# Two masked graph-attention layers over 4096 nodes with residual adds

A Trainium2 kernel in raw Bass, and a series of changes to it. Each change is traced through the code, then its result is given.

Each layer normalises `x_sb` on the Vector and Scalar engines, turns it on the Tensor engine and projects it in eight chunks of 512 columns through `norm_and_project`. The first layer walks 32 strips of 128 rows: the Tensor engine makes scores, the Vector engine adds the adjacency mask and splits the exponentials into bfloat16 halves, the Scalar engine takes the exponentials, and the Tensor engine transposes the result and multiplies it by V. Beside this the GpSimd engine makes `mask_bytes`, which are turned on the Tensor engine, shifted into `mask_words` and stored to `mask_dram`. The second layer reads a flag and takes either `fast`, which uses the stored mask, or `general`, which is a softmax with its maximum. Counting semaphores order all engines, and several buffers come in pairs chosen by the strip's parity.

## The inputs

The reference program's inputs, by name, type and shape:

~~~text
x: float32 [4096, 128]
adj: int32 [4096, 4096]
L0_gnn_Wq: float32 [128, 128]
L0_gnn_bq: float32 [128]
L0_gnn_Wk: float32 [128, 128]
L0_gnn_bk: float32 [128]
L0_gnn_Wv: float32 [128, 128]
L0_gnn_bv: float32 [128]
L1_gnn_W: float32 [128, 128]
L1_gnn_a: float32 [256, 1]
~~~

## The kernel

This version passes the check below. Parts that the changes do not touch are left out, as marked.

~~~python
from contextlib import ExitStack
import concourse.bass as bass
from concourse import mybir
DT = mybir.dt
F32, F32R, BF16, FP8, I32, U32, U8 = DT.float32, DT.float32r, DT.bfloat16, DT.float8e4, DT.int32, DT.uint32, DT.uint8
ALU = mybir.AluOpType
ACT = mybir.ActivationFunctionType
AX = mybir.AxisListType
N = 4096
D = 128
T = N // D
NC = T // 4
PART = 1024
NP = N // PART
NEG = -9000000000000000.0
LEAK = 0.01
EPS = 1e-5
LOWEST = -3.4028235e38
BYTE = 8
SAFE = 40.0
class Steps:
    def __init__(self, eng, sem, base=0):
        self.eng, self.sem, self.base, self.n = eng, sem, base, 0
    def mark(self, ins):
        self.n += 1
        ins.then_inc(self.sem, 1)
    def wait(self):
        self.eng.wait_ge(self.sem, self.base + self.n)
    def do(self, ins):
        self.mark(ins)
        self.wait()
def wait(eng, sem, value):
    if not isinstance(value, int) or value > 0:
        eng.wait_ge(sem, value)
def low_half(words):
    return words.bitcast(BF16)[:, 0::2]
def high_half(words):
    return words.bitcast(BF16)[:, 1::2]
def norm_and_project(nc, tag, ident, x_sb, stat, xc, sq, hT, weights, jobs, before=None, sems=None):
    sems = {} if sems is None else sems
    def sem(name):
        sems[name] = ctx.enter_context(nc.semaphore(f"{tag}_{name}"))
        return sems[name]
    with ExitStack() as ctx:
# ... lines 45 to 49 left out
        pt = [ctx.enter_context(nc.psum_tensor(f"{tag}_pt{i}", [D, 512], F32)) for i in range(2)]
        pp = [ctx.enter_context(nc.psum_tensor(f"{tag}_pp{i}", [D, 512], F32)) for i in range(2)]
# ... lines 52 to 54 left out
        if "sync" in weights:
            @block.sync
            def _(sp):
                weights["sync"](sp)
        if "gpsimd" in weights:
            @block.gpsimd
            def _(pool):
                weights["gpsimd"](pool)
        @block.scalar
        def _(act):
            if "scalar" in weights:
                weights["scalar"](act)
            for c in range(NC):
                act.wait_ge(centred, c + 1)
                nc.scalar.activation(sq[:, 4 * c:4 * c + 4, :], xc[:, 4 * c:4 * c + 4, :],
                                     ACT.Square).then_inc(squared, 1)
            act.wait_ge(var_ready, 1)
            nc.scalar.activation(stat[:, 2, :], stat[:, 1, :], ACT.Sqrt).then_inc(root_ready, 1)
            def hT_out(c):
                act.wait_ge(transposed, c + 1)
                nc.scalar.activation(hT[:, 512 * c:512 * c + 512], pt[c % 2][:], ACT.Copy).then_inc(hT_ready, 1)
            hT_out(0)
            for n, (job, c) in enumerate(order):
                if n % len(jobs) == 0 and c + 1 < NC:
                    hT_out(c + 1)
                act.wait_ge(product, n + 1)
                job[1](pp[n % 2], c).then_inc(high_out, 1)
            if "scalar_end" in weights:
                weights["scalar_end"](act)
        @block.vector
        def _(dve):
            steps = Steps(dve, own)
            if "vector" in weights:
                weights["vector"](dve, steps)
            for c in range(NC):
                if before:
                    dve.wait_ge(before[c], 16)
                xs = x3[:, 4 * c:4 * c + 4, :]
                m = stat[:, 0, 4 * c:4 * c + 4]
                steps.do(nc.vector.tensor_reduce(out=m, in_=xs, axis=AX.X, op=ALU.add))
                steps.do(nc.vector.tensor_scalar(m, m, 1.0 / D, None, ALU.mult))
                nc.vector.tensor_tensor(xc[:, 4 * c:4 * c + 4, :], xs, m.unsqueeze(2).to_broadcast([D, 4, D]),
                                        ALU.subtract).then_inc(centred, 1)
            for c in range(NC):
                dve.wait_ge(squared, c + 1)
                last = nc.vector.tensor_reduce(out=stat[:, 1, 4 * c:4 * c + 4], in_=sq[:, 4 * c:4 * c + 4, :],
                                               axis=AX.X, op=ALU.add)
            steps.do(last)
            nc.vector.tensor_scalar(stat[:, 1, :], stat[:, 1, :], 1.0 / D, EPS, ALU.mult, ALU.add).then_inc(var_ready, 1)
            if "vector_late" in weights:
                weights["vector_late"](dve, steps)
            dve.wait_ge(root_ready, 1)
            steps.do(nc.vector.reciprocal(stat[:, 3, :], stat[:, 2, :]))
            for c in range(NC):
                xs = xc[:, 4 * c:4 * c + 4, :]
                r = stat[:, 3, 4 * c:4 * c + 4].unsqueeze(2).to_broadcast([D, 4, D])
                nc.vector.scalar_tensor_tensor(out=xs, in0=xs, scalar=0.0, in1=r,
                                               op0=ALU.max, op1=ALU.mult).then_inc(h_ready, 1)
            for n, (job, c) in enumerate(order):
                dve.wait_ge(high_out, n + 1)
                job[2](pp[n % 2], c).then_inc(product_read, 1)
            if "vector_end" in weights:
                weights["vector_end"](dve, steps)
        @block.tensor
        def _(pe):
            weights["tensor"](pe)
            def to_hT(c):
                pe.wait_ge(h_ready, c + 1)
                if c >= 2:
                    pe.wait_ge(hT_ready, c - 1)
                for b in range(4):
                    last = nc.tensor.transpose(pt[c % 2][:, D * b:D * b + D], xc[:, 4 * c + b, :], ident[:])
                last.then_inc(transposed, 1)
            to_hT(0)
            for n, (job, c) in enumerate(order):
                if n % len(jobs) == 0:
                    if c + 1 < NC:
                        to_hT(c + 1)
                    pe.wait_ge(hT_ready, c + 1)
                if n >= 2:
                    pe.wait_ge(product_read, n - 1)
                job[0](pp[n % 2], c).then_inc(product, 1)
            if "tensor_end" in weights:
                weights["tensor_end"](pe)
def build(nc, x, adj, wq, bq, wk, bk, wv, bv, w1, a1, out):
# ... lines 140 to 142 left out
    mask_dram = nc.dram_tensor("mask_words_dram", (NC, 4, D, NC, D), U32).ap()
    with ExitStack() as whole:
        def sb(ctx, name, shape, dt):
            return ctx.enter_context(nc.sbuf_tensor(name, shape, dt))
        def pb(ctx, name, shape, dt=F32):
            return ctx.enter_context(nc.psum_tensor(name, shape, dt))
        def sem(name):
            return whole.enter_context(nc.semaphore(name))
# ... lines 151 to 158 left out
        bv_row = sb(whole, "bv_row", [1, D], F32)
        x_sb = sb(whole, "x_sb", [D, T, D], F32)
        stat = sb(whole, "stat", [D, 4, T], F32)
        row_max = sb(whole, "row_max", [D, 4, NP], F32)
        neg_max = sb(whole, "neg_max", [D, 4], F32)
        row_sum = sb(whole, "row_sum", [D, 4, NP], F32)
        pool_gate = sb(whole, "pool_gate", [D, 5], F32)
        gate = sb(whole, "gate", [D, 4 * NP], F32)
        inv_sum = sb(whole, "inv_sum", [D, 2], F32)
        const_ready, loaded, x_in = sem("const_ready"), sem("weights_loaded"), [sem(f"x_in{c}") for c in range(NC)]
        turn_done, turn_read = sem("weight_turned"), sem("turned_copied")
        scaled = sem("wq_scaled")
        with ExitStack() as first:
# ... lines 172 to 176 left out
            with ExitStack() as c1:
# ... lines 178 to 180 left out
                pw = pb(c1, "pw", [D, 512])
                def load_x(sp):
                    for c in range(NC):
                        sp.dma_start(x_sb[:, 4 * c:4 * c + 4, :], x_tiles[c]).then_inc(x_in[c], 16)
                def constants(pool):
                    pool.memset(ones_row[:], 1.0).then_inc(const_ready, 1)
                    pool.memset(ident[:], 0.0).then_inc(const_ready, 1)
                    pool.wait_ge(const_ready, 2)
                    pool.affine_select(out=ident[:], in_=ident[:], compare_op=ALU.not_equal, fill=1.0, base=0,
                                       pattern=[[-1, D]], channel_multiplier=1).then_inc(const_ready, 1)
# ... lines 191 to 214 left out
                def cols(c):
                    return slice(512 * c, 512 * c + 512)
                def by_tile(ps):
                    return ps[:].rearrange("p (t f) -> p t f", f=D)
# ... lines 219 to 250 left out
            q_ready, s_ready, masked = sem("q_strip_ready"), sem("scores_ready"), sem("scores_masked")
            max_ready, exp_done, split_done = sem("max_ready"), sem("exp_done"), sem("split_done")
            t_done, pT_ready, pv_done = sem("p_transposed"), sem("pT_ready"), sem("pv_done")
            acc_out, att_ready, att_exp_ready, epi_done = (
                sem("acc_out"), sem("att_ready"), sem("att_exp_ready"), sem("epilogue_done"))
            own = sem("vector_steps")
            gate_ready = sem("pool_gate_ready")
            bytes_ready, m_turned, m_words, m_stored = (
                sem("mask_bytes_ready"), sem("mask_turned"), sem("mask_words_ready"), sem("mask_stored"))
            STEPS = 5
            with ExitStack() as c2:
                scores = [sb(c2, f"scores{i}", [D, N], F32) for i in range(2)]
                mask = sb(c2, "mask_neg", [D, N], BF16)
# ... lines 264 to 267 left out
                att = sb(c2, "att", [D, D], F32)
                att_exp = sb(c2, "att_exp", [D, D], F32)
                att_elu = sb(c2, "att_elu", [D, D], F32)
                ps_s = [pb(c2, f"ps_s{i}", [D, PART]) for i in range(2)]
                ps_t = [pb(c2, f"ps_t{i}", [D, 512]) for i in range(2)]
                ps_a = pb(c2, "ps_acc", [D, 2, D])
                mask_bytes = [sb(c2, f"mask_bytes{i}", [D, N], U8) for i in range(2)]
                mask_words = sb(c2, "mask_words", [D, NC, D], U32)
                ps_m = pb(c2, "ps_mask", [D, 512])
                block = c2.enter_context(nc.Block())
                def all_periods(eng, period):
                    for b in range(4):
                        period(0, b, True)
                    with eng.Fori(1, NC - 1) as c:
                        for b in range(4):
                            period(c, b, True)
                    for b in range(4):
                        period(NC - 1, b, b < 3)
                @block.sync
                def _(sp):
                    def load(c, b):
                        wait(sp, mask_ready, 4 * c + b - 1)
                        wait(sp, bytes_ready, 4 * c + b - 1)
                        sp.dma_start(adj_sb[b % 2][:], adj_tiles[c, b]).then_inc(adj_in[b % 2], 16)
                    def store(c, b):
                        sp.wait_ge(m_words, 2 * (4 * c + b) + 2)
                        sp.dma_start(mask_dram[c, b], mask_words[:]).then_inc(m_stored, 16)
                    load(0, 0)
                    load(0, 1)
                    load(0, 2)
                    store(0, 0)
                    load(0, 3)
                    store(0, 1)
                    with sp.Fori(1, NC) as c:
                        for b in range(4):
                            load(c, b)
                            store(c - 1 if b < 2 else c, (b + 2) % 4)
                    store(NC - 1, 2)
                    store(NC - 1, 3)
                    sp.wait_ge(m_stored, 16 * T)
                @block.gpsimd
                def _(pool):
                    nc.gpsimd.memset(pool_gate[:, 0:1], 0.0).then_inc(gate_ready, 1)
                    pool.wait_ge(gate_ready, 1)
                    def make_bytes(c, b):
                        s = 4 * c + b
                        pool.wait_ge(adj_in[b % 2], 32 * c + 16 * (b // 2 + 1))
                        wait(pool, m_turned, 2 * s - 2)
                        if not isinstance(s, int):
                            nc.gpsimd.tensor_tensor(pool_gate[:, 1 + b:2 + b], pool_gate[:, 0:1], pool_gate[:, 0:1], ALU.add)
                        nc.gpsimd.tensor_scalar(mask_bytes[b % 2][:], adj_sb[b % 2][:], 0.0, None, ALU.is_gt).then_inc(bytes_ready, 1)
                    for b in range(4):
                        make_bytes(0, b)
                    with pool.Fori(1, NC) as c:
                        for b in range(4):
                            make_bytes(c, b)
                @block.scalar
                def _(act):
                    def copy_q(t, par, n):
                        src = bass.ds(t * D, D) if not isinstance(t, int) else slice(t * D, t * D + D)
                        nc.scalar.activation(q_strip[par][:, 0, :], q_hi[:, src], ACT.Copy).then_inc(q_ready, 1)
                        nc.scalar.activation(q_strip[par][:, 1, :], q_lo[:, src], ACT.Copy).then_inc(q_ready, 1)
                    def exps(n, bn, k):
                        if k == 0:
                            act.wait_ge(max_ready, n + 1)
                        sc = scores[bn % 2][:, PART * k:PART * k + PART]
                        nc.scalar.activation(sc, sc, ACT.Exp, bias=neg_max[:, bn:bn + 1],
                                             accum_out=row_sum[:, bn, k:k + 1]).then_inc(exp_done, 1)
                    def copy_pT(s, j):
                        act.wait_ge(t_done, 8 * s + j + 1)
                        wait(act, pv_done, 8 * s + j - 3)
                        nc.scalar.activation(pT[j % 4][:], ps_t[j % 2][:], ACT.Copy).then_inc(pT_ready, 1)
                    def acc_copy(s):
                        act.wait_ge(pv_done, 8 * s + 8)
                        wait(act, att_ready, s)
                        nc.scalar.activation(acc_sb[:], ps_a[:], ACT.Copy).then_inc(acc_out, 1)
                    def elu_exp(s):
                        act.wait_ge(att_ready, s + 1)
                        wait(act, epi_done, s)
                        nc.scalar.activation(att_exp[:], att[:], ACT.Exp).then_inc(att_exp_ready, 1)
                    copy_q(0, 0, 0)
# ... lines 349 to 371 left out
                def _(dve):
                    def make_mask(c, b, s):
                        dve.wait_ge(adj_in[b % 2], 16 * (s // 2 + 1) if isinstance(s, int) else 32 * c + 16 * (b // 2 + 1))
                        src = adj_sb[b % 2][:].rearrange("p (c w b) -> p c b w", w=D, b=4)
                        nc.vector.tensor_scalar(mask[:].rearrange("p (c b w) -> p c b w", w=D, b=4), src,
                                                0.0, NEG, ALU.is_le, ALU.mult).then_inc(mask_ready, 1)
                    def add_mask(n, bn, between=None):
                        dve.wait_ge(mask_ready, n + 1)
                        wait(dve, t_done, 8 * n - 8)
                        for k in range(NP):
                            dve.wait_ge(s_ready, 4 * n + k + 1)
                            nc.vector.memset(gate[:, NP * bn + k:NP * bn + k + 1], 0.0)
                            part = slice(PART * k, PART * k + PART)
                            nc.vector.tensor_tensor_reduce(
                                out=scores[bn % 2][:, part], in0=ps_s[k % 2][:], in1=mask[:, part], scale=1.0,
                                scalar=LOWEST, op0=ALU.add, op1=ALU.max, accum_out=row_max[:, bn, k:k + 1]).then_inc(masked, 1)
                            if between and k == 2:
                                between()
                        dve.wait_ge(masked, 4 * n + 4)
                        nc.vector.tensor_reduce(out=neg_max[:, bn:bn + 1], in_=row_max[:, bn, :], axis=AX.X,
                                                op=ALU.max, negate=True).then_inc(max_ready, 1)
                    def split(n, bn):
                        for k in range(NP):
                            dve.wait_ge(exp_done, 4 * n + k + 1)
                            sc = scores[bn % 2][:, PART * k:PART * k + PART]
                            nc.vector.tensor_tensor(low_half(sc), sc, high_half(sc), ALU.subtract).then_inc(split_done, 1)
                    def normalise(s, b):
                        steps = Steps(dve, own, STEPS * s)
                        steps.do(nc.vector.tensor_reduce(out=inv_sum[:, 0:1], in_=row_sum[:, b, :], axis=AX.X, op=ALU.add))
                        steps.do(nc.vector.reciprocal(inv_sum[:, 1:2], inv_sum[:, 0:1]))
                        dve.wait_ge(acc_out, s + 1)
                        wait(dve, att_exp_ready, s)
                        steps.do(nc.vector.tensor_tensor(acc_sb[:, 0, :], acc_sb[:, 0, :], acc_sb[:, 1, :], ALU.add))
                        nc.vector.tensor_scalar(att[:], acc_sb[:, 0, :], inv_sum[:, 1:2], None, ALU.mult).then_inc(att_ready, 1)
                        return steps
                    def add_elu(s, steps):
                        dve.wait_ge(att_exp_ready, s + 1)
                        steps.do(nc.vector.tensor_scalar(att_exp[:], att_exp[:], 1.0, -1.0, ALU.min, ALU.add))
                        steps.do(nc.vector.scalar_tensor_tensor(out=att_elu[:], in0=att[:], scalar=0.0, in1=att_exp[:],
                                                                op0=ALU.max, op1=ALU.add))
                        xs = x_sb[:, s, :] if isinstance(s, int) else x_sb[:, bass.ds(s, 1), :].rearrange("p o f -> p (o f)")
                        nc.vector.tensor_tensor(xs, xs, att_elu[:], ALU.add).then_inc(epi_done, 1)
                    def mask_out(s, h):
                        dve.wait_ge(m_turned, 2 * s + h + 1)
                        if h == 0:
                            wait(dve, m_stored, 16 * s)
                        nc.vector.tensor_scalar(mask_words[:, 4 * h:4 * h + 4, :], ps_m[:].bitcast(U32).rearrange("p (c i) -> p c i", i=D),
                                                3, None, ALU.logical_shift_left).then_inc(m_words, 1)
                    make_mask(0, 0, 0)
                    add_mask(0, 0)
                    split(0, 0)
                    make_mask(0, 1, 1)
                    def period(c, b, more):
                        s, bn = 4 * c + b, (b + 1) % 4
                        first = isinstance(c, int) and c == 0 and b == 0
                        if more:
                            add_mask(s + 1, bn, lambda: mask_out(s, 0))
                        else:
                            mask_out(s, 0)
                        mask_out(s, 1)
                        if not first:
                            steps = normalise(s - 1, (b + 3) % 4)
                        if more:
                            split(s + 1, bn)
                            if not (isinstance(c, int) and c == NC - 1 and b >= 2):
                                dve.wait_ge(masked, 4 * s + 8)
                                make_mask(c + (b + 2) // 4, (b + 2) % 4, s + 2)
                        if not first:
                            add_elu(s - 1, steps)
                    all_periods(dve, period)
                    steps = normalise(T - 1, 3)
                    add_elu(T - 1, steps)
                @block.tensor
                def _(pe):
                    def make_scores(n, bn, k):
                        if k == 0:
                            pe.wait_ge(q_ready, 2 * n + 2)
                        wait(pe, masked, 4 * n + k - 1)
                        q = q_strip[bn % 2]
                        for h in range(2):
                            col = slice(PART * k + 512 * h, PART * k + 512 * h + 512)
                            o = ps_s[k % 2][:, 512 * h:512 * h + 512]
                            nc.tensor.matmul(o, q[:, 0, :], k_hi[:, col], start=True, stop=False)
                            nc.tensor.matmul(o, q[:, 0, :], k_lo[:, col], start=False, stop=False)
                            last = nc.tensor.matmul(o, q[:, 1, :], k_hi[:, col], start=False, stop=True)
                        last.then_inc(s_ready, 1)
                    def transpose(s, b, j):
                        if j % 2 == 0:
                            pe.wait_ge(split_done, 4 * s + j // 2 + 1)
                        wait(pe, pT_ready, 8 * s + j - 1)
                        for i in range(4):
                            col = 512 * j + D * i
                            last = nc.tensor.transpose(ps_t[j % 2][:, D * i:D * i + D], scores[b % 2][:, col:col + D], ident[:])
                        last.then_inc(t_done, 1)
                    def times_v(s, j):
                        pe.wait_ge(pT_ready, 8 * s + j + 1)
                        if j == 0:
                            wait(pe, acc_out, s)
                        for i in range(4):
                            words = pT[j % 4][:, D * i:D * i + D]
                            t = 4 * j + i
                            nc.tensor.matmul(ps_a[:], high_half(words), v_parts[:, t, :, :], start=(t == 0), stop=False)
                            last = nc.tensor.matmul(ps_a[:, 0, :], low_half(words), v_parts[:, t, 0, :], start=False,
                                                    stop=(t == T - 1))
                        last.then_inc(pv_done, 1)
                    for k in range(NP):
                        make_scores(0, 0, k)
                    def turn_mask(s, b, h):
                        if h == 0:
                            pe.wait_ge(bytes_ready, s + 1)
                        wait(pe, m_words, 2 * s + h)
                        words = mask_bytes[b % 2][:].bitcast(F32)
                        for i in range(4):
                            col = 512 * h + D * i
                            last = nc.tensor.transpose(ps_m[:, D * i:D * i + D], words[:, col:col + D], ident[:])
                        last.then_inc(m_turned, 1)
                    def period(c, b, more):
                        s, bn = 4 * c + b, (b + 1) % 4
                        parts = [lambda k=k: make_scores(s + 1, bn, k) for k in range(NP)] if more else []
                        for _ in range(2):
                            if parts:
                                parts.pop(0)()
                        for j in range(NC):
                            transpose(s, b, j)
                            if parts:
                                parts.pop(0)()
                            if j >= 2:
                                times_v(s, j - 2)
                            if j in (1, 4):
                                turn_mask(s, b, j // 4)
                        times_v(s, NC - 2)
                        times_v(s, NC - 1)
                    all_periods(pe, period)
        with ExitStack() as second:
            h_sb = sb(second, "h_sb", [D, T, D], F32)
            s_col = sb(second, "s_col", [D, T, 2], F32)
# ... lines 508 to 517 left out
            with ExitStack() as c3:
# ... lines 519 to 567 left out
                def s2_copy(ps, c):
                    nc.scalar.activation(s2_row[:, 512 * c:512 * c + 512], ps[:], ACT.Copy)
                    nc.scalar.wait_ge(second_sems["product_read"], 4 * c + 1)
                    for i in range(2):
                        last = nc.scalar.activation(v1[i][:, 4 * c:4 * c + 4, 0, 0:D], weighted[i][:], ACT.Copy)
                    return last
                def weights_low(ps, c):
                    nc.vector.wait_ge(second_sems["product_read"], 4 * c + 2)
                    for i in range(2):
                        last = nc.vector.tensor_tensor(v1[i][:, 4 * c:4 * c + 4, 1, D], w_col[:, i, 4 * c:4 * c + 4],
                                                       v1[i][:, 4 * c:4 * c + 4, 0, D], ALU.subtract)
                    return last
                def lows(pool):
                    for c in range(NC):
                        pool.wait_ge(second_sems["high_out"], 4 * c + 3)
                        for i in range(2):
                            last = nc.gpsimd.tensor_tensor(v1[i][:, 4 * c:4 * c + 4, 1, 0:D], weighted[i][:],
# ... lines 585 to 597 left out
                def find_top(dve, steps):
                    nc.vector.tensor_copy(h_sum[:], ph[:])
                    nc.vector.tensor_reduce(out=top[:, 0:1], in_=s_col[:, :, 1], axis=AX.X, op=ALU.max)
                    nc.vector.tensor_reduce(out=top[:, 1:2], in_=s_col[:], axis=AX.XY, op=ALU.max,
                                            apply_absolute_value=True).then_inc(top_ready, 1)
                    dve.wait_ge(top_t, 1)
                    steps.do(nc.vector.tensor_reduce(out=top_turned[:], in_=pw2[0:2, 0:D], axis=AX.X, op=ALU.max))
                    nc.vector.tensor_scalar(top_diag[:], ident[0:2, 0:2], top_turned[:], None, ALU.mult).then_inc(top_d, 1)
                    dve.wait_ge(top_b, 1)
                    steps.do(nc.vector.tensor_copy(top[:], pw2[:, 0:2]))
                    steps.do(nc.vector.tensor_scalar(flag[:], top[:, 1:2], SAFE, None, ALU.is_le))
                def spread_top(pe):
                    pe.wait_ge(top_ready, 1)
                    nc.tensor.transpose(pw2[0:2, 0:D], top[:], ident[:]).then_inc(top_t, 1)
                    pe.wait_ge(top_d, 1)
                    nc.tensor.matmul(pw2[:, 0:2], ones[0:2, :], top_diag[:], start=True, stop=True).then_inc(top_b, 1)
                second_sems = {}
                norm_and_project(nc, "second", ident, x_sb, stat, h_sb, sq2, hT2,
                                 dict(vector_late=copy_wa, tensor=project_a, gpsimd=lows, vector_end=find_top,
                                      tensor_end=spread_top),
                                 [(s_product, s_weights, weigh), (s1_product, s1_copy, weights_high),
                                  (s2_product, s2_copy, weights_low), (hw_product, hw_copy, hw_add)], sems=second_sems)
            prep_exp, ac_ready = sem("prep_exponents"), sem("ac_ready")
            words_in, cut_done, parts_ready, strip_done = (
                [sem("words_in_even"), sem("words_in_odd")], sem("compared"), sem("mask_cut"), sem("strip_summed"))
            sums_out, epi2, stored = sem("sums_out"), sem("result_ready"), [sem("even_results_stored"), sem("odd_results_stored")]
            own2 = sem("second_vector_steps")
            g_adj, g_mask, g_max, g_exp, g_split = (sem(f"g_{n}") for n in ("adj_in", "mask_ready", "max", "exp", "split"))
            g_t, g_pT, g_pv, g_acc, g_out, g_stored = (
                sem(f"g_{n}") for n in ("transposed", "pT_ready", "pv_done", "acc_out", "out_ready", "stored"))
            g_own, g_high = sem("g_vector_steps"), sem("g_h_high")
            with ExitStack() as c4:
# ... lines 630 to 651 left out
                F_STEPS = 6
                G_STEPS = 5
                def tile_of(m, s):
                    return m[:, s, :] if isinstance(s, int) else m[:, bass.ds(s, 1), :].rearrange("p o f -> p (o f)")
                def choose(eng, fast, general):
                    way = eng.value_load(flag[0:1, 0:1], min_val=0, max_val=1)
                    with eng.If(way == 1):
                        fast(eng)
                    with eng.If(way == 0):
                        general(eng)
                def blocks(eng, body):
                    body(0, 0)
                    body(1, 1)
# ... lines 665 to 668 left out
                def _(sp):
                    def fast(sp):
                        def load(g, par):
                            wait(sp, strip_done, 4 * g - 4)
                            src = mask_dram[g].rearrange("t w c i -> w t c i")
                            sp.dma_start(lower[par][:].rearrange("w (t c i) -> w t c i", t=4, c=NC), src).then_inc(words_in[par], 16)
                        def store(g, b):
                            sp.wait_ge(epi2, 4 * g + b + 1)
                            sp.dma_start(out_tiles[g, b], res[b % 2][:]).then_inc(stored[b % 2], 16)
                        load(0, 0)
                        load(1, 1)
                        def body(g, par, more=True):
                            for b in range(3):
                                store(g, b)
                            if more:
                                load(g + 2, par)
                            store(g, 3)
                        body(0, 0)
                        body(1, 1)
                        with sp.Fori(1, NC // 2 - 1) as h:
                            body(2 * h, 0)
                            body(2 * h + 1, 1)
                        body(NC - 2, 0, False)
                        body(NC - 1, 1, False)
                        for b in range(2):
                            sp.wait_ge(stored[b], 16 * T // 2)
                    def general(sp):
                        def strip(c, b):
                            s = 4 * c + b
                            wait(sp, g_mask, s)
                            sp.dma_start(adj_g, adj_tiles[c, b]).then_inc(g_adj, 16)
                            sp.wait_ge(g_out, s + 1)
                            sp.dma_start(out_tiles[c, b], res[0][:]).then_inc(g_stored, 16)
                        for b in range(4):
                            strip(0, b)
                        with sp.Fori(1, NC) as c:
                            for b in range(4):
                                strip(c, b)
                        sp.wait_ge(g_stored, 16 * T)
                    choose(sp, fast, general)
                @block.vector
                def _(dve):
                    def fast(dve):
# ... lines 712 to 721 left out
                        def cut(g, par):
                            wait(dve, strip_done, 4 * g - 4)
                            b8 = upper[par][:].bitcast(U8).rearrange("w (t c i b) -> w t c i b", t=4, c=NC, b=4)
                            src = (s1_row[:, 512 * g:512 * g + 512] if isinstance(g, int) else
                                   s1_row[:, bass.ds(g * 512, 512)]).rearrange("p (t i) -> p t i", t=4)
                            for c in range(NC):
                                for b in range(4):
                                    t = 4 * c + b
                                    last = nc.vector.tensor_scalar(b8[:, :, c, :, b], src, neg_s2[:, t:t + 1], float(BYTE),
                                                                   ALU.is_gt, ALU.mult)
                            last.then_inc(cut_done, 1)
                            dve.wait_ge(cut_done, 2 * g + 1)
                            dve.wait_ge(words_in[par], 16 * (g // 2 + 1) if isinstance(g, int) else 8 * g + (16 if par == 0 else 8))
                            nc.vector.tensor_tensor(upper[par][:], upper[par][:], lower[par][:], ALU.bitwise_and).then_inc(cut_done, 1)
                            dve.wait_ge(cut_done, 2 * g + 2)
                            nc.vector.tensor_tensor(lower[par][:], lower[par][:], upper[par][:], ALU.bitwise_xor).then_inc(parts_ready, 1)
                        def result(g, par, b):
                            s = 4 * g + b
                            steps = Steps(dve, own2, first_steps + F_STEPS * s)
                            dve.wait_ge(sums_out, s + 1)
                            x4 = sums[4 * par + b]
                            steps.do(nc.vector.tensor_tensor(total[:], x4[:, 0], x4[:, 1], ALU.add))
                            steps.do(nc.vector.tensor_tensor(both[:], total[:, 0], total[:, 1], ALU.add))
                            steps.do(nc.vector.tensor_scalar(empty[:], both[:, D:D + 1], 0.0, None, ALU.is_equal))
                            steps.mark(nc.vector.scalar_tensor_tensor(out=numer[:], in0=h_sum[:], scalar=empty[:], in1=both[:, 0:D],
                                                                      op0=ALU.mult, op1=ALU.add))
                            steps.do(nc.vector.scalar_tensor_tensor(out=denom[:], in0=empty[:], scalar=float(N), in1=both[:, D:D + 1],
                                                                    op0=ALU.mult, op1=ALU.add))
                            steps.do(nc.vector.reciprocal(recip[:], denom[:]))
                            assert steps.n == F_STEPS
                            wait(dve, stored[b % 2], 32 * g + 16 * (b // 2))
                            nc.vector.scalar_tensor_tensor(out=res[b % 2][:], in0=numer[:], scalar=recip[:], in1=tile_of(x_sb, s),
                                                           op0=ALU.mult, op1=ALU.add).then_inc(epi2, 1)
                        cut(0, 0)
                        def body(g, par, more=True):
                            if more:
                                cut(g + 1, 1 - par)
                            for b in range(4):
                                result(g, par, b)
# ... lines 761 to 767 left out
                    def general(dve):
                        dve.wait_ge(g_high, 1)
                        nc.vector.tensor_tensor(h_parts[:, :, 1, :], h_sb[:], h_parts[:, :, 0, :], ALU.subtract)
                        def strip(s):
# ... lines 772 to 774 left out
                            nc.vector.tensor_scalar(mask_g.rearrange("p (c b w) -> p c b w", w=D, b=4), src,
                                                    0.0, NEG, ALU.is_le, ALU.mult).then_inc(g_mask, 1)
                            wait(dve, g_t, 8 * s)
                            s1 = s_col[:, s, 0:1] if isinstance(s, int) else s_col[:, bass.ds(s, 1), 0]
                            steps.do(nc.vector.tensor_scalar(scores, s2_row[:], s1, None, ALU.add))
# ... lines 780 to 806 left out
                def _(act):
                    def fast(act):
                        act.wait_ge(prep_exp, 1)
                        nc.scalar.activation(ac[:], ac[:], ACT.Exp).then_inc(ac_ready, 1)
                        act.wait_ge(ac_ready, 1)
                        def copy_sums(g, par):
                            for b in range(4):
                                s = 4 * g + b
                                act.wait_ge(strip_done, s + 1)
                                wait(act, epi2, s - 7)
                                for k in range(2):
                                    w = ac[:, k, s:s + 1] if isinstance(s, int) else ac[:, k, bass.ds(s, 1)]
                                    last = nc.scalar.activation(sums[4 * par + b][:, k], ps_x[b % 2][k][:], ACT.Copy, scale=w)
                                last.then_inc(sums_out, 1)
                        blocks(act, copy_sums)
                    def general(act):
                        nc.scalar.activation(h_parts[:, :, 0, :], h_sb[:], ACT.Copy).then_inc(g_high, 1)
                        def strip(s):
                            act.wait_ge(g_max, s + 1)
                            nc.scalar.activation(scores, scores, ACT.Exp, bias=neg_max[:, 0:1],
                                                 accum_out=row_sum[:, 0, 0:1]).then_inc(g_exp, 1)
                            for j in range(NC):
                                act.wait_ge(g_t, 8 * s + j + 1)
                                wait(act, g_pv, 8 * s + j - 1)
                                nc.scalar.activation(pT_g[j % 2], ps_t[j % 2][:], ACT.Copy).then_inc(g_pT, 1)
                            act.wait_ge(g_pv, 8 * s + 8)
                            wait(act, g_out, s)
                            nc.scalar.activation(sums[0][:, 0, :, 0:D], ps_a[:], ACT.Copy).then_inc(g_acc, 1)
                        strip(0)
                        with act.Fori(1, T) as s:
                            strip(s)
                    choose(act, fast, general)
                @block.tensor
                def _(pe):
                    def fast(pe):
                        def body(g, par):
                            pe.wait_ge(parts_ready, g + 1)
                            for b in range(4):
                                s = 4 * g + b
                                wait(pe, sums_out, s - 1)
                                if not isinstance(s, int):
                                    nc.tensor.matmul(ps_t[0][:, 0:1], v1[0][:, 0, 0, 0:D], v1[0][:, 0, 0, 0:1], start=True, stop=True)
                                for k, m in enumerate((upper[par], lower[par])):
                                    m8 = m[:].bitcast(FP8).rearrange("w (t c i b) -> w t c b i", t=4, c=NC, b=4)
                                    for t in range(T):
                                        last = nc.tensor.matmul(ps_x[b % 2][k][:], m8[:, b, t // 4, t % 4, :], v1[k][:, t],
                                                                start=(t == 0), stop=(t == T - 1))
                                last.then_inc(strip_done, 1)
                        blocks(pe, body)
                    def general(pe):
                        def strip(s):
                            pe.wait_ge(g_split, s + 1)
                            wait(pe, g_acc, s)
                            for j in range(NC + 1):
                                if j < NC:
                                    wait(pe, g_pT, 8 * s + j - 1)
                                    for i in range(4):
                                        col = 512 * j + D * i
                                        last = nc.tensor.transpose(ps_t[j % 2][:, D * i:D * i + D], scores[:, col:col + D], ident[:])
                                    last.then_inc(g_t, 1)
                                if j >= 1:
                                    pe.wait_ge(g_pT, 8 * s + j)
                                    for i in range(4):
                                        words = pT_g[(j - 1) % 2][:, D * i:D * i + D]
                                        t = 4 * (j - 1) + i
                                        nc.tensor.matmul(ps_a[:], high_half(words), h_parts[:, t, :, :], start=(t == 0), stop=False)
                                        last = nc.tensor.matmul(ps_a[:, 0, :], low_half(words), h_parts[:, t, 0, :], start=False,
                                                                stop=(t == T - 1))
                                    last.then_inc(g_pv, 1)
                        strip(0)
                        with pe.Fori(1, T) as s:
                            strip(s)
                    choose(pe, fast, general)
_INS = ['x', 'adj', 'L0_gnn_Wq', 'L0_gnn_bq', 'L0_gnn_Wk', 'L0_gnn_bk', 'L0_gnn_Wv', 'L0_gnn_bv', 'L1_gnn_W', 'L1_gnn_a']
def kernel(**inputs):
# ... lines 882 to 886 left out
    for name in _INS:
        a = _np.ascontiguousarray(inputs[name])
        arrays[f"in_{name}"] = a
        args.append(nc.dram_tensor(f"in_{name}", a.shape, mybir.dt.from_np(a.dtype), kind="ExternalInput").ap())
    out = nc.dram_tensor("out_0", (N, D), F32, kind="ExternalOutput").ap()
# ... lines 892 to 894 left out
~~~

## The check

Each version is built for the chip and then run in the instruction-level simulator with its race detector on. The run must end, and the outputs must be finite and agree with the reference within bounds. A version can fail by a data race (a PSUM bank conflict among them), a semaphore race, a deadlock, NaN or inf, wrong values, a read of memory that it has not written, or a refusal by the build. The simulator fills memory that was never written with NaN and refuses most reads of bytes that still belong to an earlier tile.

## Change 1, to the kernel above

~~~diff
--- before.py
+++ after.py
@@ -271,7 +271,7 @@
                 ps_s = [pb(c2, f"ps_s{i}", [D, PART]) for i in range(2)]
                 ps_t = [pb(c2, f"ps_t{i}", [D, 512]) for i in range(2)]
                 ps_a = pb(c2, "ps_acc", [D, 2, D])
-                mask_bytes = [sb(c2, f"mask_bytes{i}", [D, N], U8) for i in range(2)]
+                mask_bytes = sb(c2, "mask_bytes", [D, N], U8)
                 mask_words = sb(c2, "mask_words", [D, NC, D], U32)
                 ps_m = pb(c2, "ps_mask", [D, 512])
                 block = c2.enter_context(nc.Block())
@@ -312,10 +312,10 @@
                     def make_bytes(c, b):
                         s = 4 * c + b
                         pool.wait_ge(adj_in[b % 2], 32 * c + 16 * (b // 2 + 1))
-                        wait(pool, m_turned, 2 * s - 2)
+                        wait(pool, m_turned, 2 * s)
                         if not isinstance(s, int):
                             nc.gpsimd.tensor_tensor(pool_gate[:, 1 + b:2 + b], pool_gate[:, 0:1], pool_gate[:, 0:1], ALU.add)
-                        nc.gpsimd.tensor_scalar(mask_bytes[b % 2][:], adj_sb[b % 2][:], 0.0, None, ALU.is_gt).then_inc(bytes_ready, 1)
+                        nc.gpsimd.tensor_scalar(mask_bytes[:], adj_sb[b % 2][:], 0.0, None, ALU.is_gt).then_inc(bytes_ready, 1)
                     for b in range(4):
                         make_bytes(0, b)
                     with pool.Fori(1, NC) as c:
@@ -375,7 +375,7 @@
                         src = adj_sb[b % 2][:].rearrange("p (c w b) -> p c b w", w=D, b=4)
                         nc.vector.tensor_scalar(mask[:].rearrange("p (c b w) -> p c b w", w=D, b=4), src,
                                                 0.0, NEG, ALU.is_le, ALU.mult).then_inc(mask_ready, 1)
-                    def add_mask(n, bn, between=None):
+                    def add_mask(n, bn):
                         dve.wait_ge(mask_ready, n + 1)
                         wait(dve, t_done, 8 * n - 8)
                         for k in range(NP):
@@ -385,8 +385,6 @@
                             nc.vector.tensor_tensor_reduce(
                                 out=scores[bn % 2][:, part], in0=ps_s[k % 2][:], in1=mask[:, part], scale=1.0,
                                 scalar=LOWEST, op0=ALU.add, op1=ALU.max, accum_out=row_max[:, bn, k:k + 1]).then_inc(masked, 1)
-                            if between and k == 2:
-                                between()
                         dve.wait_ge(masked, 4 * n + 4)
                         nc.vector.tensor_reduce(out=neg_max[:, bn:bn + 1], in_=row_max[:, bn, :], axis=AX.X,
                                                 op=ALU.max, negate=True).then_inc(max_ready, 1)
@@ -411,12 +409,13 @@
                                                                 op0=ALU.max, op1=ALU.add))
                         xs = x_sb[:, s, :] if isinstance(s, int) else x_sb[:, bass.ds(s, 1), :].rearrange("p o f -> p (o f)")
                         nc.vector.tensor_tensor(xs, xs, att_elu[:], ALU.add).then_inc(epi_done, 1)
-                    def mask_out(s, h):
-                        dve.wait_ge(m_turned, 2 * s + h + 1)
-                        if h == 0:
-                            wait(dve, m_stored, 16 * s)
-                        nc.vector.tensor_scalar(mask_words[:, 4 * h:4 * h + 4, :], ps_m[:].bitcast(U32).rearrange("p (c i) -> p c i", i=D),
-                                                3, None, ALU.logical_shift_left).then_inc(m_words, 1)
+                    def mask_out(s):
+                        for h in range(2):
+                            dve.wait_ge(m_turned, 2 * s + h + 1)
+                            if h == 0:
+                                wait(dve, m_stored, 16 * s)
+                            nc.vector.tensor_scalar(mask_words[:, 4 * h:4 * h + 4, :], ps_m[:].bitcast(U32).rearrange("p (c i) -> p c i", i=D),
+                                                    3, None, ALU.logical_shift_left).then_inc(m_words, 1)
                     make_mask(0, 0, 0)
                     add_mask(0, 0)
                     split(0, 0)
@@ -425,10 +424,11 @@
                         s, bn = 4 * c + b, (b + 1) % 4
                         first = isinstance(c, int) and c == 0 and b == 0
                         if more:
-                            add_mask(s + 1, bn, lambda: mask_out(s, 0))
-                        else:
-                            mask_out(s, 0)
-                        mask_out(s, 1)
+                            add_mask(s + 1, bn)
+                            if not (isinstance(c, int) and c == NC - 1 and b >= 2):
+                                dve.wait_ge(masked, 4 * s + 8)
+                                b2 = (b + 2) % 4
+                                make_mask(c + (b + 2) // 4, b2, s + 2)
                         if not first:
                             steps = normalise(s - 1, (b + 3) % 4)
                         if more:
@@ -476,11 +476,11 @@
                         last.then_inc(pv_done, 1)
                     for k in range(NP):
                         make_scores(0, 0, k)
-                    def turn_mask(s, b, h):
+                    def turn_mask(s, h):
                         if h == 0:
                             pe.wait_ge(bytes_ready, s + 1)
                         wait(pe, m_words, 2 * s + h)
-                        words = mask_bytes[b % 2][:].bitcast(F32)
+                        words = mask_bytes[:].bitcast(F32)
                         for i in range(4):
                             col = 512 * h + D * i
                             last = nc.tensor.transpose(ps_m[:, D * i:D * i + D], words[:, col:col + D], ident[:])
@@ -497,8 +497,8 @@
                                 parts.pop(0)()
                             if j >= 2:
                                 times_v(s, j - 2)
-                            if j in (1, 4):
-                                turn_mask(s, b, j // 4)
+                            if j >= 6:
+                                turn_mask(s, j - 6)
                         times_v(s, NC - 2)
                         times_v(s, NC - 1)
                     all_periods(pe, period)
~~~

The change keeps one `mask_bytes` buffer, turns the mask at `j` 6 and 7, makes `mask_out` handle both halves, and puts a `make_mask` call where the Vector `period` called `mask_out`. Two things are to be checked: whether `m_words` reaches every count that `turn_mask` and `store` wait for, and whether `make_mask` runs exactly once for each strip that `add_mask` reads.

`turn_mask(s, 1)` waits for `m_words` at `2 * s + 1`, and `store` waits for `2 * (4 * c + b) + 2`. Only `mask_out` increments `m_words`. The diff takes its calls out of `period` and puts none back, so the count stays 0. `turn_mask(0, 1)` and `store(0, 0)` can never pass.

The Vector engine breaks an order ahead of those two. In its first `period` the diff adds `make_mask(0, 2, 2)` after `add_mask(1, 1)`, and the older call after `split(1, 1)` stays, so `mask` is written twice for strip 2. The first write raises `mask_ready` to 3. Up to the second write the engine waits for `exp_done` 5 to 8, `masked` 8 and `adj_in[0]` 32. `exps` waits on `max_ready`, raised before the first write; `masked` 8 belongs to `add_mask`; `load(0, 2)` needs `mask_ready` 1 and stands ahead of `store(0, 0)`.

No wait ahead of the second write asks for `mask_ready` 3, so the two writes of `mask` race. Their values are equal; on a chip the harm is the missing `m_words`.

Verdict: it fails with a data race.

Result: the version failed with a data race.

~~~text
RaceCondition: Single-core race (core 0)
WRITE(mask_neg) without proper synchronization with prior op WRITE(mask_neg) which is DVE instruction #105, but this WRITE is only synchronized with DVE instructions through #104.
Prior Instruction I-1316 : DVE TensorScalarPtr wait:S[adj_in_even]>=32 out=[dt.bfloat16@mask_neg_set:[[4096, 128], [1, 4096]]] in=[dt.int32@adj_sb0_set:[[4096, 128], [512, 8], [1, 4], [4, 128]], 0, -9000000000000000] op0=AluOpType.is_le reverse0=False op1=AluOpType.mult reverse1=False apply_transpose=False is_tensor_scalar_addr=False is_scalar_tensor_tensor=False is_tensor_tensor_scan=False negate_second_output=False  update:S[mask_ready]++1
[cut]
~~~

## Change 2, to the kernel above

This one passes the check and is taken as given; later changes start from it.

~~~diff
--- before.py
+++ after.py
@@ -271,7 +271,7 @@
                 ps_s = [pb(c2, f"ps_s{i}", [D, PART]) for i in range(2)]
                 ps_t = [pb(c2, f"ps_t{i}", [D, 512]) for i in range(2)]
                 ps_a = pb(c2, "ps_acc", [D, 2, D])
-                mask_bytes = [sb(c2, f"mask_bytes{i}", [D, N], U8) for i in range(2)]
+                mask_bytes = sb(c2, "mask_bytes", [D, N], U8)
                 mask_words = sb(c2, "mask_words", [D, NC, D], U32)
                 ps_m = pb(c2, "ps_mask", [D, 512])
                 block = c2.enter_context(nc.Block())
@@ -312,10 +312,10 @@
                     def make_bytes(c, b):
                         s = 4 * c + b
                         pool.wait_ge(adj_in[b % 2], 32 * c + 16 * (b // 2 + 1))
-                        wait(pool, m_turned, 2 * s - 2)
+                        wait(pool, m_turned, 2 * s)
                         if not isinstance(s, int):
                             nc.gpsimd.tensor_tensor(pool_gate[:, 1 + b:2 + b], pool_gate[:, 0:1], pool_gate[:, 0:1], ALU.add)
-                        nc.gpsimd.tensor_scalar(mask_bytes[b % 2][:], adj_sb[b % 2][:], 0.0, None, ALU.is_gt).then_inc(bytes_ready, 1)
+                        nc.gpsimd.tensor_scalar(mask_bytes[:], adj_sb[b % 2][:], 0.0, None, ALU.is_gt).then_inc(bytes_ready, 1)
                     for b in range(4):
                         make_bytes(0, b)
                     with pool.Fori(1, NC) as c:
@@ -375,7 +375,7 @@
                         src = adj_sb[b % 2][:].rearrange("p (c w b) -> p c b w", w=D, b=4)
                         nc.vector.tensor_scalar(mask[:].rearrange("p (c b w) -> p c b w", w=D, b=4), src,
                                                 0.0, NEG, ALU.is_le, ALU.mult).then_inc(mask_ready, 1)
-                    def add_mask(n, bn, between=None):
+                    def add_mask(n, bn):
                         dve.wait_ge(mask_ready, n + 1)
                         wait(dve, t_done, 8 * n - 8)
                         for k in range(NP):
@@ -385,8 +385,6 @@
                             nc.vector.tensor_tensor_reduce(
                                 out=scores[bn % 2][:, part], in0=ps_s[k % 2][:], in1=mask[:, part], scale=1.0,
                                 scalar=LOWEST, op0=ALU.add, op1=ALU.max, accum_out=row_max[:, bn, k:k + 1]).then_inc(masked, 1)
-                            if between and k == 2:
-                                between()
                         dve.wait_ge(masked, 4 * n + 4)
                         nc.vector.tensor_reduce(out=neg_max[:, bn:bn + 1], in_=row_max[:, bn, :], axis=AX.X,
                                                 op=ALU.max, negate=True).then_inc(max_ready, 1)
@@ -411,12 +409,13 @@
                                                                 op0=ALU.max, op1=ALU.add))
                         xs = x_sb[:, s, :] if isinstance(s, int) else x_sb[:, bass.ds(s, 1), :].rearrange("p o f -> p (o f)")
                         nc.vector.tensor_tensor(xs, xs, att_elu[:], ALU.add).then_inc(epi_done, 1)
-                    def mask_out(s, h):
-                        dve.wait_ge(m_turned, 2 * s + h + 1)
-                        if h == 0:
-                            wait(dve, m_stored, 16 * s)
-                        nc.vector.tensor_scalar(mask_words[:, 4 * h:4 * h + 4, :], ps_m[:].bitcast(U32).rearrange("p (c i) -> p c i", i=D),
-                                                3, None, ALU.logical_shift_left).then_inc(m_words, 1)
+                    def mask_out(s):
+                        for h in range(2):
+                            dve.wait_ge(m_turned, 2 * s + h + 1)
+                            if h == 0:
+                                wait(dve, m_stored, 16 * s)
+                            nc.vector.tensor_scalar(mask_words[:, 4 * h:4 * h + 4, :], ps_m[:].bitcast(U32).rearrange("p (c i) -> p c i", i=D),
+                                                    3, None, ALU.logical_shift_left).then_inc(m_words, 1)
                     make_mask(0, 0, 0)
                     add_mask(0, 0)
                     split(0, 0)
@@ -425,17 +424,16 @@
                         s, bn = 4 * c + b, (b + 1) % 4
                         first = isinstance(c, int) and c == 0 and b == 0
                         if more:
-                            add_mask(s + 1, bn, lambda: mask_out(s, 0))
-                        else:
-                            mask_out(s, 0)
-                        mask_out(s, 1)
+                            add_mask(s + 1, bn)
+                            if not (isinstance(c, int) and c == NC - 1 and b >= 2):
+                                dve.wait_ge(masked, 4 * s + 8)
+                                b2 = (b + 2) % 4
+                                make_mask(c + (b + 2) // 4, b2, s + 2)
                         if not first:
                             steps = normalise(s - 1, (b + 3) % 4)
                         if more:
                             split(s + 1, bn)
-                            if not (isinstance(c, int) and c == NC - 1 and b >= 2):
-                                dve.wait_ge(masked, 4 * s + 8)
-                                make_mask(c + (b + 2) // 4, (b + 2) % 4, s + 2)
+                        mask_out(s)
                         if not first:
                             add_elu(s - 1, steps)
                     all_periods(dve, period)
@@ -476,11 +474,11 @@
                         last.then_inc(pv_done, 1)
                     for k in range(NP):
                         make_scores(0, 0, k)
-                    def turn_mask(s, b, h):
+                    def turn_mask(s, h):
                         if h == 0:
                             pe.wait_ge(bytes_ready, s + 1)
                         wait(pe, m_words, 2 * s + h)
-                        words = mask_bytes[b % 2][:].bitcast(F32)
+                        words = mask_bytes[:].bitcast(F32)
                         for i in range(4):
                             col = 512 * h + D * i
                             last = nc.tensor.transpose(ps_m[:, D * i:D * i + D], words[:, col:col + D], ident[:])
@@ -497,8 +495,8 @@
                                 parts.pop(0)()
                             if j >= 2:
                                 times_v(s, j - 2)
-                            if j in (1, 4):
-                                turn_mask(s, b, j // 4)
+                            if j >= 6:
+                                turn_mask(s, j - 6)
                         times_v(s, NC - 2)
                         times_v(s, NC - 1)
                     all_periods(pe, period)
~~~

## Change 3, on top of change 2

~~~diff
--- before.py
+++ after.py
@@ -307,8 +307,6 @@
                     sp.wait_ge(m_stored, 16 * T)
                 @block.gpsimd
                 def _(pool):
-                    nc.gpsimd.memset(pool_gate[:, 0:1], 0.0).then_inc(gate_ready, 1)
-                    pool.wait_ge(gate_ready, 1)
                     def make_bytes(c, b):
                         s = 4 * c + b
                         pool.wait_ge(adj_in[b % 2], 32 * c + 16 * (b // 2 + 1))
~~~

The change removes the `memset` of `pool_gate[:, 0:1]` and the wait on `gate_ready`, keeping the `tensor_tensor` in `make_bytes`. Two things are to be checked: whether `pool_gate[:, 0:1]` holds written data whenever that `tensor_tensor` reads it, and whether no remaining instruction depends on an increment of `gate_ready`.

In `make_bytes` the `tensor_tensor` stands under `if not isinstance(s, int):`. The four calls `make_bytes(0, b)` have integer `s` = 0 to 3 and skip it. Inside `pool.Fori(1, NC)` the variable `c` is a register, so each call runs it, and it takes `pool_gate[:, 0:1]` as both inputs. Its outputs are the slices `1 + b:2 + b`, columns 1 to 4, so it never writes column 0. The removed `memset` was the only printed writer of column 0. On the first trip, with `c` = 1 and `b` = 0, the waits for `adj_in[0]` at 48 and `m_turned` at 8 are followed by a read of a column that nothing has written.

`gate_ready` had one increment, on the `memset`, and one wait, the line after it. Both go together, so no printed wait is left hanging.

The simulator refuses the read of `pool_gate`. On a chip the sum of leftover bytes would go to columns 1 to 4, which no printed line reads, so only the rule on unwritten memory is broken.

Verdict: it reads memory that it has not written, or goes out of bounds.

Result: the version read memory that it had not written, or went out of bounds.

~~~text
RuntimeError: Attempt to read data for sbuf tensor pool_gate (id: 26) accessed memory that's uninitialized
~~~

## Change 4, on top of change 2

~~~diff
--- before.py
+++ after.py
@@ -313,8 +313,6 @@
                         s = 4 * c + b
                         pool.wait_ge(adj_in[b % 2], 32 * c + 16 * (b // 2 + 1))
                         wait(pool, m_turned, 2 * s)
-                        if not isinstance(s, int):
-                            nc.gpsimd.tensor_tensor(pool_gate[:, 1 + b:2 + b], pool_gate[:, 0:1], pool_gate[:, 0:1], ALU.add)
                         nc.gpsimd.tensor_scalar(mask_bytes[:], adj_sb[b % 2][:], 0.0, None, ALU.is_gt).then_inc(bytes_ready, 1)
                     for b in range(4):
                         make_bytes(0, b)
~~~

The change removes the small `tensor_tensor` on `pool_gate` that stood between the waits and the `tensor_scalar` of `make_bytes` inside the loop. Two things are to be checked: whether the waits on `adj_in` and `m_turned` both hold back the `tensor_scalar` that writes `mask_bytes`, and whether no other instruction reads columns 1 to 4 of `pool_gate`.

In the loop the GpSimd queue holds `pool.wait_ge(adj_in[b % 2], ...)`, then `wait(pool, m_turned, 2 * s)`, then the `tensor_scalar`. At `c` = 1, `b` = 0 these ask for `adj_in[0]` 48, the loads of strips 0, 2 and 4, and `m_turned` 8, two turns for each of strips 0 to 3. `load(1, 0)` itself waits for `bytes_ready` 3, so strip 2 was read before its buffer was refilled. Each `m_turned` count sits on the last of four transposes; the Trainium skill's page "TensorE: Matmul & The Clock Gate" says matmuls complete in program order, so count 8 means `mask_bytes` is free. The removed instruction carried no `then_inc` and its output was no input of the `tensor_scalar`. Both waits still stand before the write, as they do for the integer strips 1 to 3.

Columns 1 to 4 of `pool_gate` were written only by the removed line, and no printed line reads them. Column 0 keeps its `memset`, which raises `gate_ready` to the 1 that the next line waits for. Nothing loses a producer or an increment.

Verdict: it passes the check.

Result: the version passed the check.
